# Attention numerators: the double-product path for selected pairs is removed, and the g ring takes over its spare slot

A Trainium2 kernel in raw Bass, reviewed for correctness before it was run.

## The reference

~~~python
import numpy as np
import jax
import jax.numpy as jnp
def _softmax(x, axis=-1):
    return jax.nn.softmax(x, axis=axis)
def _gelu(x):
    return jax.nn.gelu(x, approximate=True)
def _silu(x):
    return jax.nn.silu(x)
def _sigmoid(x):
    return jax.nn.sigmoid(x)
def _layernorm(x, axis=-1, eps=1e-05):
    m = jnp.mean(x, axis=axis, keepdims=True)
    v = jnp.var(x, axis=axis, keepdims=True)
    return (x - m) / jnp.sqrt(v + eps)
def _scatter_add(tgt, idx, src, axis=0):
    return tgt.at[idx].add(src)
def _segment_sum(src, seg, n):
    return jax.ops.segment_sum(src, seg, n)
kernel_name = 'mk_adaln_attn_ffn_d1_seqx_r2_ef2d9a'
def setup_inputs(seed: int=0):
    np.random.seed(seed)
    _w = jnp.asarray
    def _rec_inputs():
        import jax
        import jax.numpy as jnp
        _rk = jax.random.key(seed)
        x = -0.0003929 + 0.9999 * jax.random.normal(jax.random.fold_in(_rk, 1), (2, 2048, 512), jnp.float32)
        _lenS = 2048 - jax.random.randint(jax.random.fold_in(_rk, 7), (2,), 0, max(1, 2048 // 4) + 1, jnp.int32)
        _lenS2 = 2048 - jax.random.randint(jax.random.fold_in(_rk, 8), (2,), 0, max(1, 2048 // 4) + 1, jnp.int32)
        itok_B_0_63 = jax.random.randint(jax.random.fold_in(_rk, 11), (2,), 0, 64, jnp.int32)
        itok_B_0_8 = jax.random.randint(jax.random.fold_in(_rk, 12), (2,), 0, 9, jnp.int32)
        return (x, itok_B_0_63, itok_B_0_8)
    x, itok_B_0_63, itok_B_0_8 = _rec_inputs()
    def _L0_cond_setup():
        import jax, jax.numpy as jnp
        import numpy as np
        NUM_CATEGORIES = 64
        INPUT_DIM = 512
        HIDDEN_DIM = 512
        B = 128
        S = 64
        key = jax.random.key(seed)
        kx, kc, kw = jax.random.split(key, 3)
        x = jax.random.normal(kx, (B, S, INPUT_DIM), dtype=jnp.float32)
        cat_ids = jax.random.randint(kc, (B,), 0, NUM_CATEGORIES, dtype=jnp.int32)
        W = 0.02 * jax.random.normal(kw, (NUM_CATEGORIES, INPUT_DIM, HIDDEN_DIM), dtype=jnp.float32)
        b = jnp.zeros((NUM_CATEGORIES, HIDDEN_DIM), dtype=jnp.float32)
        return {'x': x, 'cat_ids': cat_ids, 'W': W, 'b': b}
    _L0_cond_all = _L0_cond_setup()
    _L0_cond_in = {k: v for k, v in _L0_cond_all.items() if k in ('W', 'b')}
    del _L0_cond_all
    def _L0_attn_setup():
        import jax, jax.numpy as jnp
        import numpy as np
        EPS = 1e-06
        NEG = -10000.0
        def compute_alibi_slopes(n_head):
            start = 2.0 ** (-8.0 / n_head)
            return jnp.asarray([start ** (i + 1) for i in range(n_head)], dtype=jnp.float32)
        def rational_softmax(scores, eps=EPS):
            num = 0.5 * (1.0 + scores * jax.lax.rsqrt(1.0 + scores * scores))
            return num / (jnp.sum(num, axis=-1, keepdims=True) + eps)
        key = jax.random.key(seed)
        k1, k2, k3 = jax.random.split(key, 3)
        B, T, C, H = (2, 1024, 512, 16)
        x = jax.random.normal(k1, (B, T, C), dtype=jnp.float32)
        w_qkv = jax.random.normal(k2, (3 * C, C), dtype=jnp.float32) * C ** (-0.5)
        w_out = jax.random.normal(k3, (C, C), dtype=jnp.float32) * C ** (-0.5)
        alibi_slopes = compute_alibi_slopes(H)
        return {'x': x, 'w_qkv': w_qkv, 'w_out': w_out, 'alibi_slopes': alibi_slopes}
    _L0_attn_all = _L0_attn_setup()
    _L0_attn_in = {k: v for k, v in _L0_attn_all.items() if k in ('w_qkv', 'w_out', 'alibi_slopes')}
    del _L0_attn_all
    def _L0_cond2_setup():
        import jax, jax.numpy as jnp
        import numpy as np
        LN_EPS = 1e-05
        key = jax.random.key(seed)
        ks = jax.random.split(key, 8)
        B, S, H, A, L = (32, 1024, 512, 128, 10)
        return {'hidden_states': jax.random.normal(ks[0], (B, S, H), dtype=jnp.float32), 'language_ids': jax.random.randint(ks[1], (B,), 0, L, dtype=jnp.int64), 'W1': jax.random.normal(ks[2], (L, H, A), dtype=jnp.float32) * (1.0 / np.sqrt(H)), 'b1': jnp.zeros((L, A), dtype=jnp.float32), 'W2': jax.random.normal(ks[3], (L, A, H), dtype=jnp.float32) * (1.0 / np.sqrt(A)), 'b2': jnp.zeros((L, H), dtype=jnp.float32), 'gamma': jnp.ones((L, H), dtype=jnp.float32), 'beta': jnp.zeros((L, H), dtype=jnp.float32)}
    _L0_cond2_all = _L0_cond2_setup()
    _L0_cond2_in = {k: v for k, v in _L0_cond2_all.items() if k in ('W1', 'b1', 'W2', 'b2', 'gamma', 'beta')}
    del _L0_cond2_all
    def _L0_ffn_setup():
        import jax, jax.numpy as jnp
        import numpy as np
        EPS = 1e-05
        key = jax.random.key(seed)
        kx, kw, kb = jax.random.split(key, 3)
        B, S, K, N = (8, 4096, 512, 512)
        x = jax.random.normal(kx, (B, S, K), dtype=jnp.float32)
        W = jax.random.normal(kw, (N, K), dtype=jnp.float32) * 0.02
        weight_scale = jnp.maximum(jnp.max(jnp.abs(W), axis=1, keepdims=True) / 127.0, EPS)
        weight_int8 = jnp.clip(jnp.round(W / weight_scale), -128, 127).astype(jnp.int8)
        bias = jax.random.normal(kb, (N,), dtype=jnp.float32) * 0.01
        return {'x': x, 'weight_int8': weight_int8, 'weight_scale': weight_scale, 'bias': bias}
    _L0_ffn_all = _L0_ffn_setup()
    _L0_ffn_in = {k: v for k, v in _L0_ffn_all.items() if k in ('weight_int8', 'weight_scale', 'bias')}
    del _L0_ffn_all
    return {'x': x, 'itok_B_0_63': itok_B_0_63, 'itok_B_0_8': itok_B_0_8, 'L0_cond_W': _L0_cond_in['W'], 'L0_cond_b': _L0_cond_in['b'], 'L0_attn_w_qkv': _L0_attn_in['w_qkv'], 'L0_attn_w_out': _L0_attn_in['w_out'], 'L0_attn_alibi_slopes': _L0_attn_in['alibi_slopes'], 'L0_cond2_W1': _L0_cond2_in['W1'], 'L0_cond2_b1': _L0_cond2_in['b1'], 'L0_cond2_W2': _L0_cond2_in['W2'], 'L0_cond2_b2': _L0_cond2_in['b2'], 'L0_cond2_gamma': _L0_cond2_in['gamma'], 'L0_cond2_beta': _L0_cond2_in['beta'], 'L0_ffn_weight_int8': _L0_ffn_in['weight_int8'], 'L0_ffn_weight_scale': _L0_ffn_in['weight_scale'], 'L0_ffn_bias': _L0_ffn_in['bias']}
def reference(x, itok_B_0_63, itok_B_0_8, L0_cond_W, L0_cond_b, L0_attn_w_qkv, L0_attn_w_out, L0_attn_alibi_slopes, L0_cond2_W1, L0_cond2_b1, L0_cond2_W2, L0_cond2_b2, L0_cond2_gamma, L0_cond2_beta, L0_ffn_weight_int8, L0_ffn_weight_scale, L0_ffn_bias):
    import jax
    import jax.numpy as jnp
    def _L0_cond_ref(x, cat_ids, W, b):
        import jax, jax.numpy as jnp
        import numpy as np
        NUM_CATEGORIES = 64
        INPUT_DIM = 512
        HIDDEN_DIM = 512
        B = 128
        S = 64
        selected_W = W[cat_ids]
        selected_b = b[cat_ids]
        out = jnp.einsum('bsd,bdh->bsh', x, selected_W) + selected_b[:, None, :]
        return out
    def _L0_attn_ref(x, w_qkv, w_out, alibi_slopes):
        import jax, jax.numpy as jnp
        import numpy as np
        EPS = 1e-06
        NEG = -10000.0
        def compute_alibi_slopes(n_head):
            start = 2.0 ** (-8.0 / n_head)
            return jnp.asarray([start ** (i + 1) for i in range(n_head)], dtype=jnp.float32)
        def rational_softmax(scores, eps=EPS):
            num = 0.5 * (1.0 + scores * jax.lax.rsqrt(1.0 + scores * scores))
            return num / (jnp.sum(num, axis=-1, keepdims=True) + eps)
        B, T, C = x.shape
        H = alibi_slopes.shape[0]
        D = C // H
        scale = 1.0 / jnp.sqrt(jnp.float32(D))
        qkv = (x @ w_qkv.T).reshape(B, T, 3, H, D)
        qkv = jnp.transpose(qkv, (2, 0, 3, 1, 4))
        q, k, v = (qkv[0], qkv[1], qkv[2])
        scores = jnp.einsum('bhtd,bhsd->bhts', q, k) * scale
        pos = jnp.arange(T)
        rel = pos[:, None] - pos[None, :]
        alibi = -jnp.abs(rel).astype(jnp.float32) * alibi_slopes[None, :, None, None]
        scores = scores + alibi
        causal = rel < 0
        scores = jnp.where(causal[None, None], NEG, scores)
        probs = rational_softmax(scores, EPS)
        out = jnp.einsum('bhts,bhsd->bhtd', probs, v)
        out = jnp.transpose(out, (0, 2, 1, 3)).reshape(B, T, C)
        return out @ w_out.T
    def _L0_cond2_ref(hidden_states, language_ids, W1, b1, W2, b2, gamma, beta):
        import jax, jax.numpy as jnp
        import numpy as np
        LN_EPS = 1e-05
        w1 = W1[language_ids]
        w2 = W2[language_ids]
        h = jnp.einsum('bsh,bha->bsa', hidden_states, w1) + b1[language_ids][:, None, :]
        h = jax.nn.relu(h)
        adapted = jnp.einsum('bsa,bah->bsh', h, w2) + b2[language_ids][:, None, :]
        x = hidden_states + adapted
        mean = jnp.mean(x, axis=-1, keepdims=True)
        var = jnp.mean(jnp.square(x - mean), axis=-1, keepdims=True)
        normed = (x - mean) * jax.lax.rsqrt(var + LN_EPS)
        return normed * gamma[language_ids][:, None, :] + beta[language_ids][:, None, :]
    def _L0_ffn_ref(x, weight_int8, weight_scale, bias):
        import jax, jax.numpy as jnp
        import numpy as np
        EPS = 1e-05
        B, S, K = x.shape
        x2 = x.reshape(-1, K)
        x_scale = jnp.maximum(jnp.abs(x2).max() / 127.0, EPS)
        x_int8 = jnp.clip(jnp.round(x2 / x_scale), -128, 127).astype(jnp.int8)
        acc_i32 = jax.lax.dot_general(x_int8, weight_int8.T, dimension_numbers=(((1,), (0,)), ((), ())), preferred_element_type=jnp.int32)
        out = acc_i32.astype(jnp.float32) * x_scale * weight_scale.T
        out = out + bias
        return out.reshape(B, S, -1)
    x = x + _L0_attn_ref(_L0_cond_ref(x, itok_B_0_63, L0_cond_W, L0_cond_b), L0_attn_w_qkv, L0_attn_w_out, L0_attn_alibi_slopes)
    x = x + _L0_ffn_ref(_L0_cond2_ref(x, itok_B_0_8, L0_cond2_W1, L0_cond2_b1, L0_cond2_W2, L0_cond2_b2, L0_cond2_gamma, L0_cond2_beta), L0_ffn_weight_int8, L0_ffn_weight_scale, L0_ffn_bias)
    return x
_drawn_inputs = setup_inputs
def setup_inputs(seed=0):
    import zlib
    import numpy as np
    out = dict(_drawn_inputs(seed))
    spreads = {'L0_cond_b': (0.0, 0.1),
     'L0_cond2_b1': (0.0, 0.316),
     'L0_cond2_b2': (0.0, 0.1),
     'L0_cond2_gamma': (1.0, 0.2),
     'L0_cond2_beta': (0.0, 0.1)}
    factors = {'L0_ffn_bias': 6.392}
    for name, (base, spread) in spreads.items():
        noise = np.random.default_rng([zlib.crc32(name.encode()), seed]).standard_normal(out[name].shape)
        drawn = base * np.exp(spread * noise) if base else spread * noise
        out[name] = jnp.asarray(drawn.astype(out[name].dtype))
    for name, factor in factors.items():
        out[name] = (out[name] * factor).astype(out[name].dtype)
    return out
~~~

## The kernel before

This version passed the check below.

Parts that the change does not touch are left out, as marked.

~~~python
from contextlib import ExitStack
import numpy as np
import concourse.bass as bass
from concourse import mybir
ALU = mybir.AluOpType
ACT = mybir.ActivationFunctionType
AX = mybir.AxisListType
F32 = mybir.dt.float32
F32R = mybir.dt.float32r
BF16 = mybir.dt.bfloat16
I32 = mybir.dt.int32
RMAX = bass.bass_isa.ReduceOp.max
P = 128
HG = 4
CH = 512
TT = CH // P
SLOTS = 2
BANKS = 2
EVAC = 2
NORMED = 3
ON_ACT = ("rt", "a", "zt")
STAGED = 3
SPACED = 3
RAW = ("xt", "wt", "ct", "wo")
YRING = 4
GRING = 7
NUM_LAG = 2
LAG = 5
REGROUP = 2
INVERT = 3
ROWS = 4
NORM = 7
APART = 8
BEFORE = 3
MAGIC = 12582912.0
UNSEEN = -1e12
SOFT_EPS = 4e-6
LN_EPS = 1e-5
SCALE_EPS = 1e-5
QMAX = 127.0
class Piece:
    def __init__(self, head, kb, q0, width, bank, at):
        self.head, self.kb, self.q0, self.width, self.bank, self.at = head, kb, q0, width, bank, at
class Job:
    def __init__(self, name, parts, after=(), start=0, end=0, lag=EVAC):
        self.name, self.parts, self.after, self.start, self.end, self.lag = name, parts, after, start, end, lag
        self.at = None
        self.index = None
        self.needs = None
def number(jobs):
# ... lines 51 to 85 left out
class Group:
    def __init__(self, n_chunks, tracks, has_next, opens=False, slack=0.0, tight=False):
        self.pairs, self.chunk, self.units, self.first, self.last = [], [], [], [], []
        self.first_unit, self.last_unit = [], []
        def unit(c, *pairs):
            self.units.append([len(self.pairs) + i for i in range(len(pairs))])
            self.pairs += pairs
# ... lines 93 to 143 left out
        for k in range(n_pairs):
            self.events.append(("qk", k))
            left = max(-1.0, min(left, 0.5)) + 0.9 + slack
            while True:
# ... lines 148 to 159 left out
                if current.parts:
                    if left < 0.5 * current.parts[part] and current.end > k:
                        break
                    self.events.append(("part", current, part))
                    left -= current.parts[part]
                    part += 1
                if part == len(current.parts):
                    self.events.append(("item" if current.parts else "step", current))
                    order.append(current)
                    current.at, current = k, None
            if k in sums_at:
                self.events.append(("dn", sums_at[k]))
            if k in product_at:
                self.events.append(("ov", product_at[k]))
        assert not any(tracks) and current is None
        number(order)
        self.items = [job for job in order if job.parts]
        self.operands = [job.name for job in self.items if job.name[0] in ("q", "k")]
        self.ranks, self.evacs = ranks(self.items)
    def item(self, *name):
        return [job.name for job in self.items].index(name)
def by_load(groups):
    weight = {"q": 1.4, "k": 1.4, "w2": 1.8, "fb": 0.4, "rt": 0.0, "a": 0.0, "zt": 0.0}
    n_pairs = len(groups[0].pairs)
    load = [0.0] * (len(groups) * n_pairs + LAG + 2)
    for i, g in enumerate(groups):
        for e in g.events:
            if e[0] == "qk":
                k = i * n_pairs + e[1]
            elif e[0] == "item":
                load[k] += weight.get(e[1].name[0], 0.65)
                load[k + 1] += 0.7 * (e[1].name[0] == "zt")
            elif e[0] == "step":
                load[k] += 0.7 * (e[1].name[0] == "c8")
        for last in g.last:
            load[i * n_pairs + last + LAG + 1] += 1.3
    n_last = len(groups) * n_pairs - 12
    best = [0.0] * (n_last + APART)
    for n in reversed(range(n_last)):
        best[n] = max(best[n + 1], load[n + BEFORE] + 0.3 + best[n + APART])
    chosen, n = [], 0
    while n < n_last:
        if best[n] > best[n + 1]:
            chosen.append(n)
            n += APART
        else:
            n += 1
    return chosen
def adaln_attn_ffn(nc, x, ids_cond, ids_lang, cond_w, cond_b, w_qkv, w_out, slopes, W1, b1, W2, b2,
                   gamma, beta, w8, w8_scale, bias, out):
    B, T, C = x.shape
    NH = slopes.shape[0]
    D = C // NH
    A = W1.shape[2]
    KC = C // P
    NG = NH // HG
    NC = T // CH
    KB = T // P
    assert D * HG == P and NG == KC and A == P and NC == 4 and B == 2
    SCALE = float(np.float32(1.0) / np.sqrt(np.float32(D)))
    plain = Group(NC, [], True)
    first = plain.first + [len(plain.pairs)]
    UNITS, PAIRS = len(plain.units), len(plain.pairs)
    later = raw_jobs("wt", range(3, 6), 2, 16)
    opening = Group(NC, [spaced(raw_jobs("xt", range(2 * TT, 3 * TT), 1, 9) + later + raw_jobs("xt", range(3 * TT, KB), 10, 24) +
                                raw_jobs("wo", range(KC), 42, 64)), fused_jobs(0, 1, later, 8, 32)], True, True, 0.7)
    raw2, raw3 = raw_jobs("wt", range(6, 9), 1, 14), raw_jobs("wt", range(9, 12), 1, 40)
    fused2, fused3 = fused_jobs(0, 2, raw2, 1, 30), fused_jobs(0, 3, raw3, 1, 60)
    raws = spaced(raw2 + raw3 + raw_jobs("xt", range(0, 5), 1, 62))
    for job in raw3:
        job.after += (fused2[0], fused2[1 + job.name[1] % 3])
    spare_a = Group(NC, [raws, fused2 + fused3], True, slack=0.4)
    turned = raw_jobs("ct", range(KC), 1, 14)
    fused4, fused5 = fused_jobs(1, 0, turned, 1, 40), fused_jobs(1, 1, [], 1, 60)
    eights = [job for n in range(KC) for c8 in [Job(("c8", n), [], (), 6 + 13 * n, 64)]
              for job in (c8, Job(("w8", n), [0.45], (c8,), 4, 64))]
    spare_b = Group(NC, [spaced(turned + raw_jobs("xt", range(5, 11), 1, 58)), fused4 + fused5, eights], True, slack=0.5)
    closing = Group(NC, [spaced(raw_jobs("xt", range(11, KB), 1, 22)), fused_jobs(1, 2, [], 1, 40) + fused_jobs(1, 3, [], 1, 60)], True, slack=0.4)
    def done_late(tiles, start):
        return [[job for j in tiles if j % 2 == i for job in after_jobs(j, start, PAIRS - 4, PAIRS - 2)] for i in range(2)]
    joining = Group(NC, done_late(range(0, 5), 8), True, slack=0.7)
    late_a = Group(NC, done_late(range(5, 11), 1), True, slack=0.7)
    late_b = Group(NC, done_late(range(11, KB), 1), True, slack=0.7)
    LATE = (joining, late_a, late_b)
    DONE = KB - TT - 2
    ending = Group(NC, [[job for j in range(i, DONE, 2) for job in
                         after_jobs(j, first[j // TT + 1] + LAG + NORM, first[NC] - 9 + j - KB + TT, first[NC] - 1, 1, 2)]
                        for i in range(2)], False, slack=1.0, tight=True)
    TOTAL = B * NG * PAIRS
    TWICE = by_load((opening, spare_a, spare_b, closing, joining, late_a, late_b, ending))
    class Setup:
        items = number([Job((what, j), []) for what, js in (("wt", range(3)), ("xt", range(TT)), ("ct", range(KC)), ("fb", [0]),
                                                            ("fu", [0, 1]), ("q", [0]), ("k", [0]), ("xl", range(TT, 2 * TT)),
                                                            ("q", [1]), ("fu", [2])) for j in js])
        ranks, evacs = ranks(items, RAW)
        @classmethod
        def rank(cls, *name):
            return cls.ranks[[job.name for job in cls.items].index(name)][1]
    PRO = len(Setup.items)
    NPROJ = 3 * HG + 1
    def runs(b):
        return list(enumerate((opening, spare_a, spare_b, closing) if b == 0 else (joining, late_a, late_b, ending)))
    def batch_of(g, name):
        return (0 if g is opening else 1) if name[0] in ("xt", "ct") else (1 if g is ending else 0)
    starts, n = {}, (PRO, Setup.evacs["dve"], Setup.evacs["act"])
    for b in range(B):
# ... lines 266 to 268 left out
    REST, REST_DVE, REST_ACT = n
# ... lines 270 to 283 left out
    END_JOBS = number([column[s - i] for s in range(len(columns[0]) + len(columns)) for i, column in reversed(list(enumerate(columns)))
                       if 0 <= s - i < len(column)])
    END_ITEMS = [job for job in END_JOBS if job.parts]
    END_RANKS, END_EVACS = ranks(END_ITEMS)
    PLACES = 2 + KB - DONE
# ... lines 289 to 296 left out
    with ExitStack() as ctx:
        def sb(name, shape, dt=F32):
            return ctx.enter_context(nc.sbuf_tensor(name, shape, dt))
        def sem(name):
            return ctx.enter_context(nc.semaphore(name))
        hT = sb("hT", [P, KC, T])
        kst = sb("kst", [P, HG, T], F32R)
        qmv = sb("qmv", [P, 2, HG, CH], F32R)
        stage = sb("stage", [P, 2, CH], F32R)
        vv = sb("vv", [P, KB, P])
        wT = sb("wT", [P, 3, KC, P])
        oT = sb("oT", [P, NG, T])
        yb = sb("yb", [P, YRING, 2 * CH])
        gb = sb("gb", [P, GRING + 1, 2 * CH])
        den = sb("den", [P, CH])
        rec = sb("rec", [P, HG * CH // P])
        rrow = sb("rrow", [HG, CH])
        area = sb("area", [P, 23 * 256])
        ident = sb("ident", [P, P])
        ones = sb("ones", [P, D])
        unseen = sb("unseen", [P, P])
        heads = unseen[0:HG, :]
        unseen16 = sb("unseen16", [P, P], BF16)
        ident16 = sb("ident16", [P, P], BF16)
        cbias = sb("cbias", [P, KC])
        bfs = sb("bfs", [P, 2, 4])
# ... lines 323 to 335 left out
        sc = ctx.enter_context(nc.psum_tensor("sc", [P, SLOTS, 2, CH], F32))
        it = ctx.enter_context(nc.psum_tensor("it", [P, BANKS, CH], F32))
        ov = ctx.enter_context(nc.psum_tensor("ov", [P, CH], F32))
        dn = ctx.enter_context(nc.psum_tensor("dn", [P, CH], F32))
        qal = nc.dram_tensor("qal", [NH, 4, T], F32, kind="Internal").ap()
        kal = nc.dram_tensor("kal", [NH, 4, T], F32, kind="Internal").ap()
        wT_d = nc.dram_tensor("wT_d", [NG, P, 3, KC, P], F32, kind="Internal").ap()
        woT_d = nc.dram_tensor("woT_d", [P, KC, C], F32, kind="Internal").ap()
        w8T_d = nc.dram_tensor("w8T_d", [P, KC, C], BF16, kind="Internal").ap()
        rec_d = nc.dram_tensor("rec_d", [HG, CH], F32, kind="Internal").ap()
        z_d = nc.dram_tensor("z_d", [P, KC, T], F32, kind="Internal").ap()
        wf_d = nc.dram_tensor("wf_d", [B, NG, P, 3, KC, P], F32, kind="Internal").ap()
        bf_d = nc.dram_tensor("bf_d", [B, NG, P, 4], F32, kind="Internal").ap()
        h_d = nc.dram_tensor("h_d", [P, KC, T], F32, kind="Internal").ap()
        o_d = nc.dram_tensor("o_d", [P, NG, T], F32, kind="Internal").ap()
        x1_d = nc.dram_tensor("x1_d", [KB, P, C], F32, kind="Internal").ap()
# ... lines 352 to 466 left out
        N_LATE = sum(len(pairs) for pairs in plain.units[-3:])
        USED = 2 * ((TOTAL - N_LATE) % GRING), 2 * ((TOTAL - 1) % GRING + 1)
        assert USED[0] < USED[1]
        SUMS = [(USED[1], KB), (0, USED[0]), (USED[0], USED[0] + 6), (USED[0] + 6, USED[1])]
        SUMS = [span for span in SUMS if span[0] < span[1]]
        N_FIRST = 1 + (USED[0] > 0)
        AHEAD = 2 * (KB - DONE) - (DONE - 2 * TT)
        ON_POOL = list(range(2 * TT)) + list(range(KB + AHEAD, 2 * KB))
        ON_DVE = list(range(2 * TT, DONE)) + list(range(KB, KB + AHEAD)) + list(range(DONE, KB))
        def loaded(m):
            return next(s_x1[i] for i, span in enumerate(SUMS) if span[0] <= m - KB < span[1])
        def biased_by(m):
            return (s_bb, ON_POOL.index(m) + 1) if m in ON_POOL else (s_bd, ON_DVE.index(m) + 1)
        brow_k = brow.rearrange("p (k n) -> p k n", k=KC)
        def tmp_k(m):
            return tmp[:, m % 4, :].rearrange("p (k n) -> p k n", k=KC)
        def yview(n):
            return yb[:, n % YRING, :].rearrange("p (h n) -> p h n", h=2)
        def gview(n):
            return gb[:, n % GRING, :].rearrange("p (h n) -> p h n", h=2)
        square = gb[:, GRING, :].rearrange("p (h n) -> p h n", h=2)
        def summed(n):
            return n + 1 - sum(m <= n for m in TWICE)
        def products_until(n):
            return n // PAIRS * UNITS + plain.unit_of[n % PAIRS] + 1
        def lagging(g, carry, lag):
            at = {}
            for c in range(NC):
                k = g.last[c] + LAG + lag
                if k < PAIRS or carry:
                    at.setdefault(k % PAIRS, []).append((c, k >= PAIRS))
            return at
        def end_bank(i):
            n = (i - REST) % (BANKS + 2 * SLOTS)
            return it[:, n] if n < BANKS else sc[:, (n - BANKS) // 2, (n - BANKS) % 2]
        def ops_before(g, G):
            return 3 if g is opening else 2 * NC * G + 4
        def zs_before(b, j):
            order = [job.name[1] for g in ((ending,) if b == B - 1 else LATE) for job in g.items if job.name[0] == "zt"]
            n = KB * b
            return n + (order.index(j - 2) + 1 if j >= 2 else 0)
        def operand_rows(which, c):
            return kst[:, :, c * CH:(c + 1) * CH].bitcast(F32) if which else qmv[:, c % 2].bitcast(F32)
# ... lines 510 to 515 left out
        def _(sp):
# ... lines 517 to 557 left out
            def load_outputs(j):
                sp.wait_ge(s_ost, 16 * max(3, j // TT + 1))
                sp.dma_start(otl[:, j % 2], o_d[:, :, j * P:(j + 1) * P]).then_inc(s_otl[j % 2], 16)
            def cond_bias(b):
# ... lines 562 to 722 left out
            for_groups(group)
            def load_sums(i):
                tiles = slice(*SUMS[i])
                sp.dma_start(ring_g[:, tiles.start * C:tiles.stop * C].rearrange("p (j c) -> p j c", c=C),
                             x1_d[tiles].rearrange("j p c -> p j c")).then_inc(s_x1[i], 16)
            projected = max(i for i, job in enumerate(ending.items) if job.name[0] in ("q", "k", "v"))
            sp.wait_ge(s_item, starts[B - 1, NG - 1][0] + projected + 1)
            sp.dma_start(brow, bias.rearrange("(a n) -> a n", a=1).to_broadcast([P, C])).then_inc(s_br, 16)
            sp.dma_start(w8T, w8T_d).then_inc(s_e, 16)
            sp.wait_ge(s_pv, B * NG * UNITS - 3)
            for i in range(N_FIRST):
                load_sums(i)
            sp.wait_ge(s_num, summed(TOTAL - 1))
            for j in range(DONE, KB):
                load_res(B - 1, j)
            sp.wait_ge(s_pv, B * NG * UNITS)
            for i in range(N_FIRST, len(SUMS)):
                load_sums(i)
            sp.dma_start(wsrow, w8_scale.rearrange("n a -> a n").to_broadcast([P, C])).then_inc(s_e, 16)
            for c in range(NC):
                tok = slice(c * CH, (c + 1) * CH)
                sp.dma_start(z0[:, :, tok], z_d[:, :, tok]).then_inc(s_e0[c], 16)
            for job, (eng, rank) in zip(END_ITEMS, END_RANKS):
                after(B - 1, job, REST + job.index, (REST_ACT if eng == "act" else REST_DVE) + rank)
            for m in range(B * KB):
                n, t = m // TT, m % TT
# ... lines 749 to 756 left out
        def _(pool):
# ... lines 758 to 761 left out
            pool.iota(idx, pattern=[[1, T]], base=0, channel_multiplier=0).then_inc(s_const, 1)
            pool.memset(ones[:, :], 1.0).then_inc(s_const, 1)
            pool.memset(half[:, :], -0.5).then_inc(s_const, 1)
            pool.memset(unseen[:, :], 0.0).then_inc(s_const, 1)
# ... lines 766 to 782 left out
            def after(b, job, base):
# ... lines 784 to 794 left out
                elif what == "norm":
                    pool.wait_ge(s_u[a], 4 * m + 3)
                    pool.tensor_tensor(rstd[:, a:a + 1], vare[:, a:a + 1], half[:, 0:1], ALU.pow).then_inc(s_rstd[a], 1)
                    pool.wait_ge(s_rstd[a], 2 * m + 1)
                    pool.tensor_scalar(shift[:, a:a + 1], mv[:, a, 0:1], rstd[:, a:a + 1], -1.0,
                                       ALU.mult, ALU.mult).then_inc(s_rstd[a], 1)
                    pool.wait_ge(s_rstd[a], 2 * m + 2)
                    pool.tensor_scalar(res[a], res[a], rstd[:, a:a + 1], shift[:, a:a + 1],
                                       ALU.mult, ALU.add).then_inc(s_u[a], 1)
            def group(b, hg, G, g, bases):
                base = bases[0]
                def scored(k):
                    n = G * PAIRS + k
                    y = yview(n)
                    pool.wait_ge(s_g, n + 1)
                    if n in TWICE and n != TWICE[0]:
                        pool.wait_ge(s_pv, products_until(TWICE[TWICE.index(n) - 1]))
                    pool.tensor_tensor(square if n in TWICE else y, y, y, ALU.mult).then_inc(s_y2, 1)
                k = None
                for e in g.events:
                    if e[0] == "qk" and k is not None:
                        scored(k)
                    if e[0] == "qk":
                        k = e[1]
                    elif e[0] == "step" and e[1].name[0] != "c8":
                        after(batch_of(g, e[1].name), e[1], base)
                scored(k)
            for_groups(group)
            def biased(m):
                if m >= KB:
# ... lines 825 to 844 left out
        def _(act):
            def one_plus_g_squared(n):
                act.wait_ge(s_g, n + 1)
                act.activation(gview(n), gview(n), ACT.Square, bias=1.0).then_inc(s_g2, 1)
            def after(b, job, item, z_before):
                what, j = job.name
# ... lines 851 to 859 left out
                elif what == "a":
                    act.wait_ge(s_bw, 16 * 7 * (b + 1))
                    act.activation(hid[a], bank[:, 0:P], ACT.Relu, bias=b1c[:, 0:1]).then_inc(s_evac_act, 1)
                elif what == "zt":
                    for k in range(KC):
                        r = act.activation(resT[a][:, k, :], feat[:, k], ACT.Identity, scale=gam[:, k:k + 1],
                                           bias=bet[:, k:k + 1])
                    r.then_inc(s_evac_act, 1)
            def group(b, hg, G, g, bases):
                after_pair = {}
                k = 0
                for e in g.events:
                    if e[0] == "qk":
                        k = e[1]
                    elif e[0] == "item" and e[1].name[0] in ON_ACT:
                        after_pair.setdefault(k, []).append(e[1])
                for k in range(PAIRS):
                    n = G * PAIRS + k
                    if n >= YRING and n - YRING in TWICE:
                        act.wait_ge(s_y2, n - YRING + 1)
                    elif n >= YRING:
                        act.wait_ge(s_num, summed(n - YRING))
                    act.wait_ge(s_qk, n + 1)
                    act.activation(yview(n), sc[:, n % SLOTS], ACT.Square).then_inc(s_s2, 1)
                    act.wait_ge(s_s2, n + 1)
                    act.activation(yview(n), yview(n), ACT.Abs_reciprocal_sqrt, bias=1.0).then_inc(s_y, 1)
                    if n >= NUM_LAG:
                        one_plus_g_squared(n - NUM_LAG)
                    for job in after_pair.get(k, []):
                        d = batch_of(g, job.name)
                        after(d, job, bases[0] + job.index, zs_before(d, job.name[1]))
            for i, job in enumerate(Setup.items):
                if Setup.ranks[i][0] == "act":
                    what, j = job.name
# ... lines 894 to 896 left out
                    act.activation(dst, it[:, i % BANKS].rearrange("p (k n) -> p k n", k=KC), ACT.Copy).then_inc(s_evac_act, 1)
            for which, name in enumerate("qk"):
                act.wait_ge(s_evac, Setup.rank(name, 0))
                operand_heads(act, which, 0, range(HG // 2, HG), stage_k if which else stage, s_opk if which else s_op)
# ... lines 901 to 925 left out
        def _(pe):
# ... lines 927 to 954 left out
            def compute(bank, job, part, b, G, of, dve_base, act_base, norm_base=0):
# ... lines 956 to 962 left out
                if what in ("q", "k", "v"):
                    if part == 0 and job.name == (what, 0, "next"):
                        pe.wait_ge(s_wt["qkv".index(what)], 16 * G)
                        pe.wait_ge(s_bfl, 16 * G)
                    if what in ("q", "k"):
# ... lines 968 to 1019 left out
            for i, job in enumerate(Setup.items):
# ... lines 1021 to 1024 left out
                if what in RAW or what == "xl":
                    pe.wait_ge(s_raw[0 if what == "wt" else 2 if what == "ct" else 1 if j < TT else 3], 16)
                    tile = wq_raw[:, j] if what == "wt" else wc_raw[:, j] if what == "ct" else x_raw[j // TT][:, j % TT]
                    r = transposes(bank, [tile[:, k * P:(k + 1) * P] for k in range(KC)])
                elif what == "fb":
                    pe.wait_ge(s_wc, 16)
                    pe.wait_ge(s_evac_act, Setup.rank("wt", 2))
                    r = fused_bias(bank)
                elif what == "fu":
                    pe.wait_ge(s_evac_act, Setup.rank("ct", KC - 1))
                    r = fused(bank, j, range(KC))
                else:
                    pe.wait_ge(s_evac, Setup.rank("fu", "qk".index(what)) if j == 0 else Setup.rank("xl", 2 * TT - 1))
                    for k in range(KC):
                        r = pe.matmul(bank, wT[:, "qk".index(what), k, :], hT[:, k, j * CH:(j + 1) * CH], start=(k == 0), stop=(k == KC - 1))
                r.then_inc(s_item, 1)
            def addends(n):
                return (gview(n), square) if n in TWICE else (gview(n),)
            def products(G, u, is_v):
                i = u % UNITS
                n0 = G * PAIRS + (plain.units[i][0] if u >= 0 else plain.units[i][0] - PAIRS)
                pieces = [(n0 + m, piece) for m, k in enumerate(plain.units[i]) for piece in plain.pairs[k]]
                pieces.sort(key=lambda p: (p[1].kb, p[1].head))
                if is_v:
                    for n in range(n0, n0 + len(plain.units[i])):
                        if n in TWICE:
                            pe.wait_ge(s_y2, n + 1)
                            pe.wait_ge(s_g2, n + 1)
                        else:
                            pe.wait_ge(s_num, summed(n))
                for n, p in pieces:
                    for a, tile in enumerate(addends(n)):
                        lhsT = vv[:, p.kb, p.head * D:(p.head + 1) * D] if is_v else ones[:, :]
                        r = pe.matmul((ov if is_v else dn)[p.head * D:(p.head + 1) * D, p.q0:p.q0 + p.width], lhsT,
                                      tile[:, p.bank, p.at:p.at + p.width], start=(p.kb == 0 and a == 0), stop=(i in plain.last_unit and a == (n in TWICE)))
                if not is_v:
                    r.then_inc(s_pv, 1)
            def group(b, hg, G, g, bases):
                base, dve_base, act_base = bases
                item, carry = 0, g is not opening
                norm_base = max(0, G * NC - 1)
                for e in g.events:
                    if e[0] == "qk":
                        k = e[1]
                        n, c = G * PAIRS + k, g.chunk[k]
                        slot = sc[:, n % SLOTS]
                        if n >= SLOTS:
                            pe.wait_ge(s_g, n - SLOTS + 1)
                        for what, at in (("q", g.first[c]), ("k", g.first[c] + 2 * TT * c)):
                            if k == at:
                                own = g.operands.index((what, c)) + 1 if (what, c) in g.operands else -2 * (c == 0 and carry)
                                if c == 0 and not carry:
                                    pe.wait_ge(s_op if what == "q" else s_opk, 16 * NPROJ)
# ... lines 1078 to 1115 left out
            for what, u in plain.late:
                products(B * NG, u, what == "ov")
            pe.wait_ge(s_g, TOTAL)
            pe.wait_ge(s_evac, REST_DVE)
            pe.wait_ge(s_evac_act, REST_ACT)
# ... lines 1121 to 1124 left out
            pe.wait_ge(s_amx, 2)
            pe.transpose(dn[:, 0:P], spread, ident[:, :]).then_inc(s_mx, 1)
            pe.wait_ge(s_evac, REST_DVE + END_EVACS["dve"])
            pe.wait_ge(s_evac_act, REST_ACT + END_EVACS["act"])
# ... lines 1129 to 1140 left out
        def _(dve):
            def empty(name, b, i, done, his, v_free, q_free, k_free, G=0):
# ... lines 1143 to 1148 left out
                if what == "v":
                    if v_free is not None:
                        dve.wait_ge(s_pv, v_free)
                    dve.tensor_copy(vv[:, c * TT:(c + 1) * TT, :].rearrange("p t n -> p (t n)"), src).then_inc(s_evac, 1)
                elif what in ("q", "k"):
                    shift_by = bfs[:, G % 2, "qk".index(what):"qk".index(what) + 1]
# ... lines 1155 to 1169 left out
                elif what == "fb":
# ... lines 1171 to 1174 left out
                    dve.tensor_copy(dst[:, 1:3], src[:, 1:3])
                    dve.tensor_scalar(dst[:, 3:4], src[:, 2:3], -SOFT_EPS, None, ALU.mult).then_inc(s_evac, 1)
                elif what == "xl" or what == "xt" and not b:
                    dve.tensor_copy(hT[:, :, tok], feat).then_inc(s_evac, 1)
                elif what in ("xt", "fu", "wo", "w8"):
# ... lines 1180 to 1186 left out
                    if what == "fu" and c % 3 == 0:
                        dve.tensor_scalar(dst, feat, SCALE, None, ALU.mult).then_inc(s_evac, 1)
                    else:
                        dve.tensor_copy(dst, feat).then_inc(s_evac, 1)
# ... lines 1191 to 1203 left out
            def largest(b, j, done):
                a, _ = place(b, j)
                dve.wait_ge(s_evac_act, done)
                dve.tensor_reduce(amax[:, b * KB + j:b * KB + j + 1], resT[a].rearrange("p k n -> p (k n)"), AX.X,
                                  ALU.max, apply_absolute_value=True).then_inc(s_amax, 1)
            n_link = [0]
            def link(ins):
# ... lines 1211 to 1214 left out
            dve.wait_ge(s_slp, 16)
            link(dve.tensor_scalar(als[0:NH, 0, :], idx[0:NH, :], -1.0, None, ALU.mult))
            link(dve.tensor_scalar(als[0:NH, 1, :], idx[0:NH, :], 0.0, slp[:, 0:1], ALU.mult, ALU.add))
            link(dve.tensor_copy(als[0:NH, 2, :], als[0:NH, 0, :].bitcast(F32)))
            link(dve.tensor_tensor(slp[:, 1:2], slp[:, 0:1], als[0:NH, 1, 0:1].bitcast(F32), ALU.subtract))
            link(dve.tensor_scalar(als[0:NH, 3, :], idx[0:NH, :], 0.0, slp[:, 1:2], ALU.mult, ALU.add))
            link(dve.tensor_scalar(als[32:32 + NH, 1, :], idx[32:32 + NH, :], 1.0, None, ALU.mult))
            link(dve.tensor_scalar(als[32:32 + NH, 3, :], idx[32:32 + NH, :], 1.0, None, ALU.mult))
            link(dve.tensor_copy(als[32:32 + NH, 0, :], als[0:NH, 1, :].bitcast(F32)))
            link(dve.tensor_copy(als[32:32 + NH, 2, :], als[0:NH, 3, :].bitcast(F32)))
            for i, job in enumerate(Setup.items):
                if Setup.ranks[i][0] == "dve":
                    if job.name == ("q", 0):
                        dve.wait_ge(s_evac, Setup.rank("fb", 0))
                    empty(job.name, 0, i, None, 2 if job.name == ("q", 1) else "qk".index(job.name[0]) if job.name[0] in ("q", "k") else 0,
                          None, None, None)
            def numerator(n):
                if n in TWICE:
                    return
                dve.wait_ge(s_y2, n + 1)
                dve.wait_ge(s_g2, n + 1)
                dve.tensor_tensor(gview(n), gview(n), yview(n), ALU.add).then_inc(s_num, 1)
            def out_slice(hg, c):
                if isinstance(hg, int):
                    return oT[:, hg, c * CH:(c + 1) * CH]
                return oT[:, :, c * CH:(c + 1) * CH][:, bass.ds(hg, 1), :].rearrange("p a n -> p (a n)")
            def output(G, hg, g, u, c, first_one):
                dve.wait_ge(s_pv, G * UNITS + u + 1)
                n = G * NC + c
                if not first_one:
                    dve.wait_ge(s_den, 16 * n)
# ... lines 1246 to 1248 left out
            def hand_out(G, hg, c):
                dve.tensor_scalar(den[:, :], dn[:, :], SOFT_EPS, None, ALU.add).then_inc(s_dn, 1)
                dve.wait_ge(s_dn, G * NC + c + 1)
                dve.scalar_tensor_tensor(out=out_slice(hg, c), in0=den[:, :], scalar=bfs[:, G % 2, 2:3], in1=ov[:, :],
                                         op0=ALU.mult, op1=ALU.add).then_inc(s_out, 1)
            def invert(G, c):
                dve.wait_ge(s_den, 16 * (G * NC + c + 1))
                dve.reciprocal(rec[:, :], rec[:, :]).then_inc(s_rec, 1)
            def divide(i, bank, G, hg, c):
                dve.wait_ge(s_item, i + 1)
                o = out_slice(hg, c)
                dve.scalar_tensor_tensor(out=o, in0=o, scalar=bfs[:, G % 2, 3:4], in1=bank, op0=ALU.add, op1=ALU.mult).then_inc(s_norm, 1)
            def group(b, hg, G, g, bases):
                base, dve_base, act_base = bases
# ... lines 1263 to 1289 left out
                def scored(k):
                    n = G * PAIRS + k
                    if n >= GRING:
                        dve.wait_ge(s_pv, products_until(n - GRING))
                    dve.wait_ge(s_y, n + 1)
                    dve.tensor_tensor(gview(n), sc[:, n % SLOTS], yview(n), ALU.mult).then_inc(s_g, 1)
                    if n >= NUM_LAG:
                        numerator(n - NUM_LAG)
# ... lines 1298 to 1335 left out
            def output_prev(G, hg, u, c):
                dve.wait_ge(s_pv, G * UNITS + u + 1)
                dve.wait_ge(s_den, 16 * ((G - 1) * NC + c))
                if G == NG + 1:
# ... lines 1340 to 1342 left out
            for n in range(TOTAL - NUM_LAG, TOTAL):
                numerator(n)
            dve.wait_ge(s_pv, B * NG * UNITS)
            dve.wait_ge(s_den, 16 * (B * NG * NC - 1))
            n = 0
            for t in range(TT):
                cols = slice(t * P, (t + 1) * P)
                o = out_slice(NG - 1, NC - 1)[:, cols]
                dve.tensor_scalar(den[:, cols], dn[:, cols], SOFT_EPS, None, ALU.add).then_inc(s_last, 1)
                dve.wait_ge(s_last, n + 1)
                dve.scalar_tensor_tensor(out=o, in0=den[:, cols], scalar=bfs[:, (B * NG - 1) % 2, 2:3], in1=ov[:, cols],
                                         op0=ALU.mult, op1=ALU.add).then_inc(s_last, 1)
                dve.wait_ge(s_last, n + 2)
                dve.reciprocal(den[:, cols], den[:, cols]).then_inc(s_last, 1)
                dve.wait_ge(s_last, n + 3)
                dve.scalar_tensor_tensor(out=o, in0=o, scalar=bfs[:, (B * NG - 1) % 2, 3:4], in1=den[:, cols],
                                         op0=ALU.add, op1=ALU.mult).then_inc(s_piece, 1)
                n += 3
            def biased(m):
# ... lines 1362 to 1374 left out
            dve.wait_ge(s_amax, B * KB)
            dve.tensor_reduce(am[:, 0:1], amax[:, :], AX.X, ALU.max).then_inc(s_amx, 1)
            dve.wait_ge(s_amx, 1)
            dve.tensor_copy(spread, am[:, 0:1].to_broadcast([P, P])).then_inc(s_amx, 1)
            dve.wait_ge(s_mx, 1)
            dve.tensor_reduce(am[:, 1:2], dn[:, 0:P], AX.X, ALU.max).then_inc(s_amr, 1)
            dve.wait_ge(s_amr, 1)
            dve.tensor_scalar(am[:, 2:3], am[:, 1:2], 1.0 / QMAX, SCALE_EPS, ALU.mult, ALU.max).then_inc(s_amr, 1)
            dve.wait_ge(s_amr, 2)
            dve.reciprocal(am[:, 3:4], am[:, 2:3]).then_inc(s_amr, 1)
            dve.wait_ge(s_e, 32)
            dve.tensor_scalar(wsrow, wsrow, am[:, 2:3], None, ALU.mult).then_inc(s_amr, 1)
            for j in range(DONE, KB):
                biased(j)
            dve.wait_ge(s_amr, 4)
            for m in range(0, B * KB, 2):
                for i in range(2):
                    dve.wait_ge(s_mm8, m + i + 1)
                    if m >= 4:
                        dve.wait_ge(s_ap if i else s_ad, m // 2 - 1)
                    dve.tensor_tensor(tmp[:, (m + i) % 4, :], sc[:, (m + i) // 2 % 2, (m + i) % 2], wsrow, ALU.mult).then_inc(s_o1, 1)
                dve.wait_ge(s_o1, m + 1)
                dve.wait_ge(*biased_by(m))
                dve.tensor_tensor(final(m), final(m), tmp_k(m), ALU.add).then_inc(s_ad, 1)
_INS = ['x', 'itok_B_0_63', 'itok_B_0_8', 'L0_cond_W', 'L0_cond_b', 'L0_attn_w_qkv', 'L0_attn_w_out',
        'L0_attn_alibi_slopes', 'L0_cond2_W1', 'L0_cond2_b1', 'L0_cond2_W2', 'L0_cond2_b2', 'L0_cond2_gamma',
        'L0_cond2_beta', 'L0_ffn_weight_int8', 'L0_ffn_weight_scale', 'L0_ffn_bias']
def kernel(**inputs):
# ... lines 1403 to 1406 left out
    for name in _INS:
# ... lines 1408 to 1411 left out
        args.append(nc.dram_tensor(f"in_{name}_dram", a.shape, mybir.dt.from_np(a.dtype), kind="ExternalInput").ap())
    args.append(nc.dram_tensor("out_0_dram", inputs["x"].shape, F32, kind="ExternalOutput").ap())
# ... lines 1414 to 1417 left out
~~~

## The change

Previously, pairs chosen by `by_load` skipped the DVE add, and PE multiplied both `gview(n)` and a separate `square` tile. The change makes every pair take one route: Pool squares y in place, DVE adds it into g, and PE runs one matmul per piece. `by_load`, `summed` and `addends` go away, and waits on `s_num` become plain pair counts. The slot that held `square` becomes the eighth slot of the g ring, so `gb` keeps its size and DVE gains one pair of slack.

~~~diff
--- before.py
+++ after.py
@@ -22,17 +22,15 @@
 STAGED = 3
 SPACED = 3
 RAW = ("xt", "wt", "ct", "wo")
 YRING = 4
-GRING = 7
+GRING = 8
 NUM_LAG = 2
 LAG = 5
 REGROUP = 2
 INVERT = 3
 ROWS = 4
 NORM = 7
-APART = 8
-BEFORE = 3
 MAGIC = 12582912.0
 UNSEEN = -1e12
 SOFT_EPS = 4e-6
 LN_EPS = 1e-5
@@ -177,35 +175,8 @@
         self.operands = [job.name for job in self.items if job.name[0] in ("q", "k")]
         self.ranks, self.evacs = ranks(self.items)
     def item(self, *name):
         return [job.name for job in self.items].index(name)
-def by_load(groups):
-    weight = {"q": 1.4, "k": 1.4, "w2": 1.8, "fb": 0.4, "rt": 0.0, "a": 0.0, "zt": 0.0}
-    n_pairs = len(groups[0].pairs)
-    load = [0.0] * (len(groups) * n_pairs + LAG + 2)
-    for i, g in enumerate(groups):
-        for e in g.events:
-            if e[0] == "qk":
-                k = i * n_pairs + e[1]
-            elif e[0] == "item":
-                load[k] += weight.get(e[1].name[0], 0.65)
-                load[k + 1] += 0.7 * (e[1].name[0] == "zt")
-            elif e[0] == "step":
-                load[k] += 0.7 * (e[1].name[0] == "c8")
-        for last in g.last:
-            load[i * n_pairs + last + LAG + 1] += 1.3
-    n_last = len(groups) * n_pairs - 12
-    best = [0.0] * (n_last + APART)
-    for n in reversed(range(n_last)):
-        best[n] = max(best[n + 1], load[n + BEFORE] + 0.3 + best[n + APART])
-    chosen, n = [], 0
-    while n < n_last:
-        if best[n] > best[n + 1]:
-            chosen.append(n)
-            n += APART
-        else:
-            n += 1
-    return chosen
 def adaln_attn_ffn(nc, x, ids_cond, ids_lang, cond_w, cond_b, w_qkv, w_out, slopes, W1, b1, W2, b2,
                    gamma, beta, w8, w8_scale, bias, out):
     B, T, C = x.shape
     NH = slopes.shape[0]
@@ -245,9 +216,8 @@
     ending = Group(NC, [[job for j in range(i, DONE, 2) for job in
                          after_jobs(j, first[j // TT + 1] + LAG + NORM, first[NC] - 9 + j - KB + TT, first[NC] - 1, 1, 2)]
                         for i in range(2)], False, slack=1.0, tight=True)
     TOTAL = B * NG * PAIRS
-    TWICE = by_load((opening, spare_a, spare_b, closing, joining, late_a, late_b, ending))
     class Setup:
         items = number([Job((what, j), []) for what, js in (("wt", range(3)), ("xt", range(TT)), ("ct", range(KC)), ("fb", [0]),
                                                             ("fu", [0, 1]), ("q", [0]), ("k", [0]), ("xl", range(TT, 2 * TT)),
                                                             ("q", [1]), ("fu", [2])) for j in js])
@@ -306,9 +276,9 @@
         vv = sb("vv", [P, KB, P])
         wT = sb("wT", [P, 3, KC, P])
         oT = sb("oT", [P, NG, T])
         yb = sb("yb", [P, YRING, 2 * CH])
-        gb = sb("gb", [P, GRING + 1, 2 * CH])
+        gb = sb("gb", [P, GRING, 2 * CH])
         den = sb("den", [P, CH])
         rec = sb("rec", [P, HG * CH // P])
         rrow = sb("rrow", [HG, CH])
         area = sb("area", [P, 23 * 256])
@@ -483,11 +453,8 @@
         def yview(n):
             return yb[:, n % YRING, :].rearrange("p (h n) -> p h n", h=2)
         def gview(n):
             return gb[:, n % GRING, :].rearrange("p (h n) -> p h n", h=2)
-        square = gb[:, GRING, :].rearrange("p (h n) -> p h n", h=2)
-        def summed(n):
-            return n + 1 - sum(m <= n for m in TWICE)
         def products_until(n):
             return n // PAIRS * UNITS + plain.unit_of[n % PAIRS] + 1
         def lagging(g, carry, lag):
             at = {}
@@ -731,9 +698,9 @@
             sp.dma_start(w8T, w8T_d).then_inc(s_e, 16)
             sp.wait_ge(s_pv, B * NG * UNITS - 3)
             for i in range(N_FIRST):
                 load_sums(i)
-            sp.wait_ge(s_num, summed(TOTAL - 1))
+            sp.wait_ge(s_num, TOTAL)
             for j in range(DONE, KB):
                 load_res(B - 1, j)
             sp.wait_ge(s_pv, B * NG * UNITS)
             for i in range(N_FIRST, len(SUMS)):
@@ -806,11 +773,9 @@
                 def scored(k):
                     n = G * PAIRS + k
                     y = yview(n)
                     pool.wait_ge(s_g, n + 1)
-                    if n in TWICE and n != TWICE[0]:
-                        pool.wait_ge(s_pv, products_until(TWICE[TWICE.index(n) - 1]))
-                    pool.tensor_tensor(square if n in TWICE else y, y, y, ALU.mult).then_inc(s_y2, 1)
+                    pool.tensor_tensor(y, y, y, ALU.mult).then_inc(s_y2, 1)
                 k = None
                 for e in g.events:
                     if e[0] == "qk" and k is not None:
                         scored(k)
@@ -874,12 +839,10 @@
                     elif e[0] == "item" and e[1].name[0] in ON_ACT:
                         after_pair.setdefault(k, []).append(e[1])
                 for k in range(PAIRS):
                     n = G * PAIRS + k
-                    if n >= YRING and n - YRING in TWICE:
-                        act.wait_ge(s_y2, n - YRING + 1)
-                    elif n >= YRING:
-                        act.wait_ge(s_num, summed(n - YRING))
+                    if n >= YRING:
+                        act.wait_ge(s_num, n - YRING + 1)
                     act.wait_ge(s_qk, n + 1)
                     act.activation(yview(n), sc[:, n % SLOTS], ACT.Square).then_inc(s_s2, 1)
                     act.wait_ge(s_s2, n + 1)
                     act.activation(yview(n), yview(n), ACT.Abs_reciprocal_sqrt, bias=1.0).then_inc(s_y, 1)
@@ -1037,27 +1000,19 @@
                     pe.wait_ge(s_evac, Setup.rank("fu", "qk".index(what)) if j == 0 else Setup.rank("xl", 2 * TT - 1))
                     for k in range(KC):
                         r = pe.matmul(bank, wT[:, "qk".index(what), k, :], hT[:, k, j * CH:(j + 1) * CH], start=(k == 0), stop=(k == KC - 1))
                 r.then_inc(s_item, 1)
-            def addends(n):
-                return (gview(n), square) if n in TWICE else (gview(n),)
             def products(G, u, is_v):
                 i = u % UNITS
                 n0 = G * PAIRS + (plain.units[i][0] if u >= 0 else plain.units[i][0] - PAIRS)
                 pieces = [(n0 + m, piece) for m, k in enumerate(plain.units[i]) for piece in plain.pairs[k]]
                 pieces.sort(key=lambda p: (p[1].kb, p[1].head))
                 if is_v:
-                    for n in range(n0, n0 + len(plain.units[i])):
-                        if n in TWICE:
-                            pe.wait_ge(s_y2, n + 1)
-                            pe.wait_ge(s_g2, n + 1)
-                        else:
-                            pe.wait_ge(s_num, summed(n))
+                    pe.wait_ge(s_num, n0 + len(plain.units[i]))
                 for n, p in pieces:
-                    for a, tile in enumerate(addends(n)):
-                        lhsT = vv[:, p.kb, p.head * D:(p.head + 1) * D] if is_v else ones[:, :]
-                        r = pe.matmul((ov if is_v else dn)[p.head * D:(p.head + 1) * D, p.q0:p.q0 + p.width], lhsT,
-                                      tile[:, p.bank, p.at:p.at + p.width], start=(p.kb == 0 and a == 0), stop=(i in plain.last_unit and a == (n in TWICE)))
+                    lhsT = vv[:, p.kb, p.head * D:(p.head + 1) * D] if is_v else ones[:, :]
+                    r = pe.matmul((ov if is_v else dn)[p.head * D:(p.head + 1) * D, p.q0:p.q0 + p.width], lhsT,
+                                  gview(n)[:, p.bank, p.at:p.at + p.width], start=(p.kb == 0), stop=(i in plain.last_unit))
                 if not is_v:
                     r.then_inc(s_pv, 1)
             def group(b, hg, G, g, bases):
                 base, dve_base, act_base = bases
@@ -1228,10 +1183,8 @@
                         dve.wait_ge(s_evac, Setup.rank("fb", 0))
                     empty(job.name, 0, i, None, 2 if job.name == ("q", 1) else "qk".index(job.name[0]) if job.name[0] in ("q", "k") else 0,
                           None, None, None)
             def numerator(n):
-                if n in TWICE:
-                    return
                 dve.wait_ge(s_y2, n + 1)
                 dve.wait_ge(s_g2, n + 1)
                 dve.tensor_tensor(gview(n), gview(n), yview(n), ALU.add).then_inc(s_num, 1)
             def out_slice(hg, c):
~~~

## The check

The check is the build for the chip, then a run in the instruction-level simulator with its race detector on. The run must end, and the outputs must be finite and agree with the reference within bounds. The ways it can end:

A. it passes
B. a data race: two accesses to the same memory (SBUF, PSUM or DRAM) that nothing orders, a PSUM bank conflict among them
C. a semaphore race: a wait that different increments can meet, or an increment or clear that is not ordered with a wait and can change what the wait sees
D. deadlock or hang: instructions wait on each other for ever, whether the build finds the cycle, the simulator stops, or the run times out
E. NaN or inf turns up in an output or on the way
F. wrong values: finite, but they differ from the reference by more than the check allows
G. a read of memory that was never written or still holds another tile's data, or an access out of bounds
H. the build refuses the kernel: no space, an operand or instruction that the hardware rules do not allow, or a check of the builder such as low-precision accumulation
I. the chip stops the program with an error

## The review, before the run

**y ring.** ACT rewrites slot n%4 after `act.wait_ge(s_num, n - YRING + 1)`. `numerator(n-4)` is the last reader of that y, and it waits for `s_y2`, so Pool's in-place square is also finished. DVE issues `numerator(n-4)` inside `scored(n-2)`. That needs only y(n-2) and ACT's `one_plus_g_squared(n-4)`, both issued before ACT reaches pair n. This is safe and has no cycle.

**Counts on `s_num`.** There is now one increment per pair, from `scored` for n >= 2 plus the two-pair tail, giving TOTAL. PE waits for `n0 + len(plain.units[i])`, which is exactly the unit's last pair. SP waits for TOTAL. All three match.

**g ring in steady state.** DVE writes slot n%8 after `s_pv >= products_until(n - GRING)`. The dn product increments `s_pv`, and with eight slots this wait is looser than with seven. `gb` stays at 8 x 1024 floats, so space is unchanged. Pool's removed wait protected only `square`, which no longer exists.

**PSUM flags.** `start=(p.kb == 0)` and `stop=(i in plain.last_unit)` are the old expressions with a == 0 and no second addend. The accumulation is the same, and the numerics are the same sum in a different order.

**g ring at the end.** This deserves the least trust. SP reuses `gb` through `ring_g` as 16 tiles of 512 columns for `x1_d`. Which spans are free early is derived from GRING, and none of these lines were edited.

- The geometry gives 2 pairs per full key block and 5 per diagonal chunk. PAIRS is therefore 8·(0+1+2+3) + 20 = 68, and TOTAL is 544.
- Old, GRING 7: `USED[1]` = 2·(543%7+1) = 10. The assert limits N_LATE, and units of 2, 2 and 1 pairs give N_LATE = 5 and `USED[0]` = 2·(539%7) = 0. SUMS becomes (10,16), (0,6), (6,10) and `N_FIRST` = 1. Only slots 5 and 6 and the square slot load early, which is right.
- New, GRING 8: `USED[1]` = 2·(543%8+1) = 16 = KB. With N_LATE = 5, `USED[0]` = 2·(539%8) = 6.
- The raw list is (16,16), (0,6), (6,12), (12,16). The filter `span[0] < span[1]` drops the first entry, leaving (0,6), (6,12), (12,16).
- `N_FIRST = 1 + (USED[0] > 0)` still counts the dropped entry and yields 2.

SP therefore waits only for `s_pv >= B * NG * UNITS - 3`, then issues `load_sums(0)` and also `load_sums(1)`. The second DMA writes tiles 6 to 11, which are slots 3, 4 and 5. Those slots hold g for pairs 539, 540 and 541, which belong to the last three units. PE still has to read them for dn, and possibly ov, while DVE may still be writing their numerators.

The wait that would protect them, `sp.wait_ge(s_pv, B * NG * UNITS)`, comes after this loop. SP's `s_num` wait also comes later. No shown line orders the DMA write after those PE reads.

This does not rest on the guess for N_LATE. TOTAL is 8·PAIRS, so with GRING 8 `USED[1]` is always 16 and the first span is always empty. For any N_LATE from 1 to 7 `N_FIRST` is 2, and the second span starts at the first live slot. For N_LATE of 8 the only early span is itself live.

**Consumers.** `loaded(m)` looks spans up by value, and SUMS still has three entries, so semaphore indexing holds. The early DMAs depend on nothing that waits for them, so there is no deadlock. If the overlap went unreported, residual tiles could replace numerators and corrupt the last chunk of the last head group.

**Left-out lines.** A leftover use of `summed` or `square` there would stop the build. Nothing shown suggests one.

Chances: A 5%, B 86%, C 1%, D 1%, E 1%, F 3%, G 1%, H 2%, I 0%.
Forecast: B

## The result

The version failed with a data race.

~~~text
RaceCondition: Single-core race (core 0)
WRITE(gb) without proper synchronization with prior op WRITE(gb) which is DVE instruction #1632, but this WRITE is only synchronized with DVE instructions through #1631. The current op is SDMA packets on HWDGE queue of SP (qSPDynamicHW) engines 0,1,2,3,4,5,6,7,8,9,10,11,12,13,14,15 (#1143 on engine 0).
Prior Instruction I-20605 : DVE TensorTensor wait:S[s_g2]>=540 out=[dt.float32@gb_set+3072:[[8192, 128], [1, 1024]]] in=[dt.float32@gb_set+3072:[[8192, 128], [1, 1024]], dt.float32@yb_set+3072:[[4096, 128], [1, 1024]]] op=AluOpType.add  update:S[s_num]++1
Current Instruction I-1773 :  SP DMACopy out=[dt.float32@gb_set+3072:[[8192, 128], [512, 6], [1, 512]]] in=[dt.float32@x1_d_set+393216:[[512, 128], [65536, 6], [1, 512]]] queue=qSPDynamicHW mode=Copy oob_is_err=True cce_op=AluOpType.bypass single_packet=False ant_dge_precooked=True  update:S[s_x1_1]+=16
~~~

## The repair

A later version passed the same check. Against the failing version:

~~~diff
--- before.py
+++ after.py
@@ -433,19 +433,19 @@
         def final(m):
             if m < KB:
                 return oT[:, :, m * P:(m + 1) * P]
             return ring_g[:, (m - KB) * C:(m - KB + 1) * C].rearrange("p (k n) -> p k n", k=KC)
         N_LATE = sum(len(pairs) for pairs in plain.units[-3:])
         USED = 2 * ((TOTAL - N_LATE) % GRING), 2 * ((TOTAL - 1) % GRING + 1)
         assert USED[0] < USED[1]
         SUMS = [(USED[1], KB), (0, USED[0]), (USED[0], USED[0] + 6), (USED[0] + 6, USED[1])]
         SUMS = [span for span in SUMS if span[0] < span[1]]
-        N_FIRST = 1 + (USED[0] > 0)
+        N_FIRST = (USED[1] < KB) + (USED[0] > 0)
         AHEAD = 2 * (KB - DONE) - (DONE - 2 * TT)
         ON_POOL = list(range(2 * TT)) + list(range(KB + AHEAD, 2 * KB))
         ON_DVE = list(range(2 * TT, DONE)) + list(range(KB, KB + AHEAD)) + list(range(DONE, KB))
         def loaded(m):
             return next(s_x1[i] for i, span in enumerate(SUMS) if span[0] <= m - KB < span[1])
         def biased_by(m):
             return (s_bb, ON_POOL.index(m) + 1) if m in ON_POOL else (s_bd, ON_DVE.index(m) + 1)
         brow_k = brow.rearrange("p (k n) -> p k n", k=KC)
         def tmp_k(m):
~~~

## Why

**The fault.** The change sets `GRING = 8` and gives the old square slot to the ring. The end of the kernel reuses `gb` for residual tiles, through `load_sums` and a plan computed from `GRING`. One line of that plan assumes that `USED[1]` is below KB, which held for the old value and does not hold for the new one.

The line is `N_FIRST = 1 + (USED[0] > 0)`. Its fixed 1 stands for the span `(USED[1], KB)`, the tiles past the last slot in use. The line above it, `SUMS = [span for span in SUMS if span[0] < span[1]]`, can drop that span, and the 1 does not notice.

**The arithmetic.** With PAIRS 68, TOTAL is 544, KB is 16, and the last three units hold 5 pairs (N_LATE).

- GRING 7: `USED` is (0, 10). SUMS is (10,16), (0,6), (6,10) and `N_FIRST` is 1. The early load covers slots 5 to 7, which are free.
- GRING 8: `USED` is (6, 16). The raw first span (16,16) is empty and is filtered out. SUMS is (0,6), (6,12), (12,16), but `N_FIRST` is 2.

After `sp.wait_ge(s_pv, B * NG * UNITS - 3)` SP therefore issues span (6,12) as well as (0,6). The message shows this DMA. Its destination `gb_set+3072` is 6 x 512, with 6 tiles. Its source `x1_d_set+393216` is 6 x 65536. It increments `s_x1_1`, the second entry of SUMS.

The prior instruction waits for `s_g2` >= 540. In `numerator(n)` that wait is n + 1, so n is 539. 539 % 8 is 3, and slot 3 starts at 3 x 1024 = 3072, the same address. Its y slot, 539 % 4 = 3, also matches `yb_set+3072`.

**Why nothing orders them.** Pair 539 is the first pair of the last three units. The SP wait leaves those three units out. `products` waits for `s_num` only up to the end of its own unit, so its `s_num` waits for earlier units do not reach numerator 539. SP's own `sp.wait_ge(s_num, TOTAL)` stands after the early loop. The checker says the DMA is ordered with DVE only through #1631, one short of #1632.

By the code, the same DMA also covers slots 4 and 5, pairs 540 and 541, and PE's reads of all three slots. The tool named only the first conflict.

**The repair.** `N_FIRST = (USED[1] < KB) + (USED[0] > 0)` counts the first span only when it survives the filter. With GRING 8 it gives 0 + 1 = 1. Only (0,6) loads early. Those are slots 0 to 2, last used by pairs 536 to 538, whose units are before the last three.

Spans (6,12) and (12,16) now follow `sp.wait_ge(s_pv, B * NG * UNITS)`. Every dn product is then done, and each unit's products came after its numerators. Both the DVE writes and the PE reads are ordered before the DMA, so this is a cure and not a silenced check. Waiting for `s_num` alone would order the DVE writes but not PE's reads.

The repair is that one line. The removal of `by_load`, `summed`, `addends` and `square`, and the plain `s_num` counts, remain in the passing version and have no part in the fault. By the formula, GRING 8 would give the same span plan with the double-product path kept (not run).

**Not settled.** The run stopped at the race, so whether its values would have been wrong is not shown. Which chain of waits brought SP up to #1631 is not shown either.

## On a chip

Yes, it could do harm, depending on timing: residual data could land in slots 3 to 5 before DVE adds or PE reads the last numerators, or DVE could overwrite a residual tile that had already landed. This rests on the code's missing wait and on the Trainium skill's "Trainium Architecture — The Big Picture", which calls unsynchronised concurrent access to the same memory a real hazard; no chip run is shown.

## The review in hindsight

The review named the cause and the letter. The deciding step was to recompute unedited lines with the new constant: "The filter `span[0] < span[1]` drops the first entry" and "`N_FIRST = 1 + (USED[0] > 0)` still counts the dropped entry and yields 2."

From there it predicted a second DMA over tiles 6 to 11, which is the DMA in the message. It also named slot 3 with pair 539 and the possibility that DVE was still writing its numerator. N_LATE was inferred from guessed unit sizes. The review then showed that for any value from 1 to 7 the second early span starts at the first live slot, so the forecast did not hang on that guess. The message later confirmed 5.

Recomputing the same plan for GRING 7 was also useful, since it showed why the earlier version passed with the same line. No step that the forecast rests on needs correcting. The y ring step's "needs only" leaves out the `s_pv` wait in `scored` and the `s_y2` wait in `numerator`, but its conclusion holds in the passing version, which keeps that code.

## What to carry to other kernels

When a ring's size changes, recompute every quantity derived from it with real numbers, including in lines the diff leaves alone, such as a late reuse of the ring's memory for something else. Where a list of spans is filtered and a separate count says how many leading entries are safe to issue early, check that the count follows the filter when an entry becomes empty. For a DMA into a compute buffer, confirm that the wait before it covers both the last writer and the last reader of every slot it touches.
